# A change to a kernel

A Trainium2 kernel in raw Bass. Each change is traced through the code before it is run; then its result is given, and at the end why.

## The inputs

From the reference program:

~~~python
kernel_name = 'mk_adj_resnorm_d4_adj_128_6c685b'
~~~

The reference program's inputs, by name, type and shape:

~~~text
x: float32 [16, 1024, 128]
adj: float32 [16, 1024, 1024]
nodemask: int32 [16, 1024]
L0_gnn_U: float32 [128, 128]
L1_gnn_Wv: float32 [128, 128]
L1_gnn_bv: float32 [128]
L1_gnn_Wk: float32 [128, 128]
L1_gnn_bk: float32 [128]
L1_gnn_Wq: float32 [128, 128]
L1_gnn_bq: float32 [128]
L2_gnn_W: float32 [128, 128]
L2_gnn_a: float32 [4, 64]
L3_gnn_Wr1: float32 [128, 128]
L3_gnn_Wx1: float32 [128, 128]
L3_gnn_b1: float32 [128]
L3_gnn_g1: float32 [128]
L3_gnn_be1: float32 [128]
L3_gnn_Wr2: float32 [128, 128]
L3_gnn_Wx2: float32 [128, 128]
L3_gnn_b2: float32 [128]
L3_gnn_g2: float32 [128]
L3_gnn_be2: float32 [128]
L3_gnn_Wr3: float32 [128, 128]
L3_gnn_Wx3: float32 [128, 128]
L3_gnn_b3: float32 [128]
L3_gnn_g3: float32 [128]
L3_gnn_be3: float32 [128]
L3_gnn_Wl: float32 [384, 128]
L3_gnn_bl: float32 [128]
~~~

## The kernel

This version passes the check below. Parts that the changes do not touch are left out, as marked.

~~~python
from contextlib import ExitStack
import concourse.bass as bass
from concourse import mybir
G, N, D = 16, 1024, 128
P = 128
T = N // P
HALF = N // 2
HEADS = 4
DH = D // HEADS
EPS = 1e-5
BIG = 9.0e15
CLAMP = 9.0e13
SLOPE = 0.2
W32 = 32
CH = N // W32
QB = 2
GROUP = 4 * QB
MAGIC = 8388608.0
USES_START = ["xt", "y", "agg", "agg"]
def uses_of(first=False, last=False):
    u = ["x1t", "q", "k", "v", "s", "s"] + ([] if first else ["x3t"])
    for i in range(T):
        u += ["t"] + (["s"] if i + 2 < T else []) + ["o"]
    u += ([] if last else ["xt", "y"]) + ["x2t", "wh", "wh", "sj"] + ([] if last else ["agg", "agg"])
    return u + ["qa", "sj", "qa", "sj", "qa", "sj", "qa"]
USES = uses_of()
RING = 3
HEAD_SLOT = 3
PLAN = (2, 1, 1, 1, 1, 1, 1, 2, 1, 1, 0, 2, 2, 2, 2)
PLAN_LATE = (0, 0, 0, 0, 0, 0, 0, 0, 0, 2, 2, 4, 4, 4, 4)
# ... lines 31 to 45 stand in the diff
    f32, bf16, f16 = mybir.dt.float32, mybir.dt.bfloat16, mybir.dt.float16
    u8, i32 = mybir.dt.uint8, mybir.dt.int32
    ALU, ACT, AX = mybir.AluOpType, mybir.ActivationFunctionType, mybir.AxisListType
    V, A, PE, GP = nc.vector, nc.scalar, nc.tensor, nc.gpsimd
    x, adj, mask_rows, U0, Wv, bv, Wk, bk, Wq, bq, W2, a2 = S.inputs_0_to_2
    dilated, x3_dram, h_dram = S.dilated, S.x3_dram, S.h_dram
    ident, ident16, row0, eps_t = S.ident, S.ident16, S.row0, S.eps_t
    ctx = ExitStack()
    with ctx:
        def sb(name, shape, dt):
            return ctx.enter_context(nc.sbuf_tensor(name, shape, dt))
        def sem(name):
            return ctx.enter_context(nc.semaphore(name))
        bigI = sb("bigI", [P, P], bf16)
        ones0 = sb("ones0", [P, P], bf16)
        negbig = sb("negbig", [P, HALF], bf16)
# ... lines 62 to 68 left out
        adjb = [sb(f"adj{i}", [P, T, N], bf16) for i in range(2)]
        xns = [sb(f"xn{i}", [P, T, D], f32) for i in range(2)]
        xTs = [sb(f"xT{i}", [P, N], f32) for i in range(2)]
        pN = sb("pN", [P, 2, N], f32)
        wload = pN[:, 0, 0:4 * D].rearrange("p (i d) -> p i d", i=4)
        pT_qa = sb("pT_qa", [P, HEADS * T * 66], f32)
        pT = pT_qa[:, 0:2 * N].rearrange("p (i j c) -> p i j c", i=2, j=T)
        qa = pT_qa[:, :].rearrange("p (h t c) -> p h t c", h=HEADS, t=T)
        qT = sb("qT", [P, N], f32)
        kT = sb("kT", [P, N], f32)
        y3 = pN[:, :, :].rearrange("p i c -> p (i c)").bitcast(bf16)[:, 0:3 * T * (D + 1)]\
            .rearrange("p (s t c) -> p s t c", s=3, t=T)
        y_rest = kT[:, :].rearrange("p (t c) -> p t c", t=T)
        agg = qT[:, :].rearrange("p (t c) -> p t c", t=T)
# ... lines 83 to 87 left out
        rden = sb("rden", [P, T], f32)
# ... lines 89 to 91 left out
        mv = sb("mv", [P, T, 2], f32)
        std = sb("std", [P, T], f32)
        shift = sb("shift", [P, T], f32)
# ... lines 95 to 103 left out
        bias = sb("bias", [P, QB, CH], f32)
# ... lines 105 to 116 left out
        num, even_up, big, first, last, after = (small[:, i, :] for i in range(6))
# ... lines 118 to 129 left out
        ps = ctx.enter_context(nc.psum_tensor("ps", [P, SLOTS, N], f32))
# ... lines 131 to 137 left out
        full = {k: sem(f"{k}_in_psum") for k in counts(USES)}
        read = {k: sem(f"{k}_read") for k in counts(USES)}
        s_adj = [sem(f"adj{i}_loaded") for i in range(2)]
        s_x = [sem(f"x{i}_loaded") for i in range(2)]
        s_parts = sem("y_parts_ready")
# ... lines 143 to 145 left out
        s_shift = sem("shift_ready")
# ... lines 147 to 166 left out
        cn = counts(USES)
        def done(b, kind, i=0):
# ... lines 169 to 173 left out
        def nth(b, kind_count, i=0):
            return b * kind_count + (i + 1)
        block = ctx.enter_context(nc.Block())
        @block.sync
        def _(sp):
# ... lines 179 to 191 left out
            def graph(b, par, last=False, more=True):
                sp.wait_ge(s_xn, norm(b, 2, last))
                sp.dma_start(x3_dram[b].rearrange("(t p) d -> p t d", p=P), xns[par][:, :, :]).then_inc(s_xnst, 16)
                sp.wait_ge(read["x3t"], nth(b, 1))
                sp.dma_start(h_dram[0, b], xTs[par][:, :]).then_inc(s_hT, 16)
                if more:
                    sp.wait_ge(s_xnst, nth(b, 16, 15))
                    load(b + 2, par)
            def store_dilation(half):
                sp.wait_ge(s_dil, half + 1)
# ... lines 202 to 224 left out
        def _(gp):
# ... lines 226 to 234 left out
            gp.drain()
# ... lines 236 to 240 left out
            gp.drain()
            for q in range(4):
# ... lines 243 to 245 left out
                gp.drain()
# ... lines 247 to 249 left out
                gp.drain()
            GP.tensor_copy(ident16[:, :], ident[:, :])
            GP.tensor_scalar(bigI[:, :], ident[:, :], BIG, None, ALU.mult)
            gp.drain().then_inc(s_const, 1)
            def wait(semaphore, value):
                gp.wait_ge(semaphore, value)
                gp.sem_inc(s_turn, 1)
            def load_adj(b, par, first_one=False):
                if not first_one:
                    gp.wait_ge(s_used, (b - 1) * TILES2)
                gp.dma_start(adjb[par][:, :, :], adj[b].rearrange("(t p) c -> p t c", p=P)).then_inc(s_adj[par], 16)
            def load_dilation(half):
                for q in range(4):
                    for g in range(QB):
# ... lines 264 to 266 left out
                        gp.dma_start(mrow_i[32 * q:32 * q + 32, g, :], mask_rows[b]).then_inc(s_M, 16)
            def graph(b, par, more=True, second_half=False):
                for i in range(T):
                    wait(read["s"], done(b, "s", i))
                    GP.tensor_scalar(pN[:, i % 2, :], pN[:, i % 2, :], 1.0, None, ALU.min)
                    gp.drain().then_inc(s_clamped, 1)
                if second_half:
                    wait(s_Mst, 16 * GROUP)
                    load_dilation(1)
                wait(s_smax, nth(b, 1))
                GP.partition_all_reduce(gmax[:, :], smax[:, :], P, bass.bass_isa.ReduceOp.max).then_inc(s_gmax, 1)
                for h in range(HEADS):
                    for i in range(TP):
                        wait(s_sgn, nth(b, TILES2, T * h + i))
                        GP.tensor_tensor(sgn[:, i, :], sgn[:, i, :], adjb[par][:, i, :], ALU.mult)
                        gp.drain().then_inc(s_ind, 1)
                if more:
                    load_adj(b + 2, par)
# ... lines 285 to 298 left out
        def _(pe):
# ... lines 300 to 305 left out
            PE.matmul(ps[:, 1, 0:2 * HEADS], wt[:, 3, :], ablk[:, :], start=True, stop=True).then_inc(s_wa, 1)
            pe.wait_ge(s_wac, 1)
            def ring(b, uses, before):
                at = [0]
                def slot():
                    n = at[0]
                    at[0] += 1
                    if n >= RING:
                        pe.wait_ge(read[uses[n - RING]], done(b, uses[n - RING], number(uses, n - RING)))
                    elif before == USES_START:
                        pe.wait_ge(read["agg"], 2)
                    elif before:
                        m = max(m for m in range(len(before)) if m % RING == n)
                        pe.wait_ge(read[before[m]], done(b - 1, before[m], number(before, m)))
                    return ps[:, n % RING, :]
                return slot
            def transposes(slot, kind, src):
                o = slot()
                for t in range(T):
                    ins = PE.transpose(o[:, P * t:P * t + P], src[:, t, :], ident[:, :])
                ins.then_inc(full[kind], 1)
            def x_times_u(b, par, slot):
# ... lines 328 to 331 left out
                for t in range(T):
                    ins = PE.matmul(o[:, P * t:P * t + P], xTs[par][:, P * t:P * t + P], u0[:, :], start=True, stop=True)
                ins.then_inc(full["y"], 1)
            def aggregate(b, par, slot):
                pe.wait_ge(s_adj[par], half_of(b, par))
                pe.wait_ge(s_parts, nth(b, 1))
                for i in range(T):
                    if i % 4 == 0:
                        o = slot()
                    r = 256 * (i % 4)
                    for j in range(T):
                        w = adjb[par][:, j, P * i:P * i + P]
                        PE.matmul(o[:, r:r + 129], w, y3[:, 0, j, :], start=(j == 0), stop=False)
                        PE.matmul(o[:, r:r + 128], w, y3[:, 1, j, 0:D], start=False, stop=False)
                        ins = PE.matmul(o[:, r:r + 128], w, y3[:, 2, j, 0:D], start=False, stop=(j == T - 1))
                    if i % 4 == 3:
                        ins.then_inc(full["agg"], 1)
            def graph(b, par, before=USES, last=False):
                first = before == USES_START
                uses = uses_of(first, last)
# ... lines 352 to 355 left out
                for kind, w in (("q", 2), ("k", 1)):
                    o = slot()
                    pe.wait_ge(read["x1t"], nth(b, 1))
                    for c in range(2):
                        ins = PE.matmul(o[:, HALF * c:HALF * c + HALF], wt[:, w, :], xT[:, HALF * c:HALF * c + HALF],
# ... lines 361 to 363 left out
                for t in range(T):
                    PE.matmul(o[:, P * t:P * t + P], xT[:, P * t:P * t + P], wt[:, 0, :], start=True, stop=False)
                    ins = PE.matmul(o[:, P * t:P * t + P], row0[:, :], bvrow[:, :], start=False, stop=True)
# ... lines 367 to 477 left out
                def slot(kind):
                    n = uses.index(kind, at[0])
                    at[0] = n + 1
                    act.wait_ge(full[kind], done(b, kind, number(uses, n)))
                    return ps[:, n % RING, :]
# ... lines 483 to 591 left out
        def _(v):
# ... lines 593 to 712 left out
            def ring(b, uses):
                at = [0]
                def slot(kind):
                    n = uses.index(kind, at[0])
                    at[0] = n + 1
                    v.wait_ge(full[kind], done(b, kind, number(uses, n)))
                    return ps[:, n % RING, :]
# ... lines 720 to 728 left out
            def scale_and_shift(count):
                v.wait_ge(s_std, count)
# ... lines 731 to 733 left out
                v.drain().then_inc(s_shift, 1)
            def y_parts(slot):
# ... lines 736 to 739 left out
                V.tensor_tensor(y_rest, y, y3[:, 0, :, 0:D], ALU.subtract).then_inc(read["y"], 1)
# ... lines 741 to 745 left out
                V.tensor_copy(y3[:, 2, :, 0:D], y_rest).then_inc(s_parts, 1)
            def degrees(slot, c):
                a = slot("agg").rearrange("p (t d) -> p t d", t=4)
                V.reciprocal(odn[:, 4 * c:4 * c + 4], a[:, :, D]).then_inc(s_aggd, 1)
            def add_aggregate(b, xn):
                v.wait_ge(read["agg"], nth(b, 2, 1))
                V.tensor_tensor(xn[:, :, :], xn[:, :, :], agg, ALU.add)
            def graph(b, par, t0, plan=PLAN, first=False, last=False):
                pieces = [p for s in range(4) for p in dilation_pieces(t0 + s)]
                uses = uses_of(first, last)
# ... lines 756 to 768 left out
                def row_max(i):
                    V.reduce_max(mx[:, 0, i:i + 1], slot("s"), AX.X)
                    v.drain()
                    V.tensor_scalar(mx[:, 1, i:i + 1], mx[:, 0, i:i + 1], CLAMP, -1.0, ALU.min, ALU.mult).then_inc(s_nmx, 1)
                uses_of_o = [n for n, kind in enumerate(uses) if kind == "o"]
                def add_attended(i):
                    v.wait_ge(full["o"], done(b, "o", i))
# ... lines 776 to 794 left out
                v.wait_ge(read["wh"], nth(b, cn["wh"], 1))
# ... lines 796 to 818 left out
                def mask(h):
                    for i in range(TP, T):
                        v.wait_ge(s_sgn, nth(b, TILES2, T * h + i))
                        V.tensor_tensor(sgn[:, i, :], sgn[:, i, :], adjb[par][:, i, :], ALU.mult).then_inc(s_indv, 1)
                def combine(h):
                    v.wait_ge(s_used, nth(b, TILES2, T * h + T - 1))
                    o = ps[:, HEAD_SLOT, :].rearrange("p (t d) -> p t d", t=T)
                    v.wait_ge(read["qa"], done(b, "qa", h))
# ... lines 827 to 856 left out
            def start_half(half):
                v.wait_ge(s_M, 32 * GROUP * (half + 1))
# ... lines 859 to 873 left out
            with v.Fori(1, G // 4) as pair:
                for par in range(2):
                    graph(pair * 2 + par, par, pair * 8 + 4 * par)
# ... lines 877 to 879 left out
            with v.Fori(1, G // 4 - 1) as pair:
                for par in range(2):
                    graph(pair * 2 + (GROUP + par), par, pair * 8 + 4 * par)
            graph(G - 2, 0, CH - 8)
            graph(G - 1, 1, CH - 4, plan=PLAN_LAST, last=True)
            scale_and_shift(norm(G - 1, 2, True))
            v.drain().then_inc(s_dil, 1)
def layer_3(nc, S):
    f32, bf16, u8, i32 = mybir.dt.float32, mybir.dt.bfloat16, mybir.dt.uint8, mybir.dt.int32
    ALU, ACT, AX = mybir.AluOpType, mybir.ActivationFunctionType, mybir.AxisListType
    V, A, PE, GP = nc.vector, nc.scalar, nc.tensor, nc.gpsimd
    mask_tiles, blocks, Wl, bl = S.inputs_3
    ident, ident16, row0, eps_t = S.ident, S.ident16, S.row0, S.eps_t
    L = len(blocks)
    ctx = ExitStack()
    with ctx:
        def sb(name, shape, dt):
            return ctx.enter_context(nc.sbuf_tensor(name, shape, dt))
        def sem(name):
            return ctx.enter_context(nc.semaphore(name))
        wrx = sb("wrx", [P, L, 2 * D], f32)
        wrx_s = sb("wrx_s", [P, 2 * D], f32)
        wl = sb("wl", [P, L, D], f32)
        wl_s = sb("wl_s", [P, L, D], f32)
        brow = sb("brow", [P, L + 1, 2 * D], f32)
        gb = sb("gb", [P, L, 2], f32)
        crow = sb("crow", [P, 2 * D], f32)
        blrow = sb("blrow", [P, D], f32)
        mask_i = sb("mask_i", [P, G, T], i32)
        mf = sb("mf", [P, G, T], f32)
        ad = [sb(f"ad{i}", [P, T, N], bf16) for i in range(2)]
        adt = [sb(f"adt{i}", [P, T, N], bf16) for i in range(2)]
# ... lines 912 to 925 stand in the diff
        xo = [sb(f"xo{i}", [P, T, D], f32) for i in range(2)]
# ... lines 927 to 944 stand in the diff
        s_bns = sem("bn_std_ready")
        s_beta = sem("beta_ready")
        s_crow = sem("crow_in_psum")
        s_crowc = sem("crow_copied")
        s_pin = [sem(f"final{i}_loaded") for i in range(2)]
        s_pp = sem("projection_in_psum")
# ... lines 951 to 956 stand in the diff
            return g * count + (i + 1)
        def even(g, par):
            return g * 8 + (16 - 8 * par)
        def each_graph(eng, body):
            body(0, 0, True)
            body(1, 1, True)
# ... lines 963 to 968 stand in the diff
            sp.dma_start(mask_i[:, :, :], mask_tiles).then_inc(s_w, 16)
            for l, (Wr, Wx, b, g, be) in enumerate(blocks):
                sp.dma_start(wrx[:, l, 0:D], Wr).then_inc(s_w, 16)
                sp.dma_start(wrx[:, l, D:2 * D], Wx).then_inc(s_w, 16)
                sp.dma_start(wl[:, l, :], Wl[D * l:D * l + D, :]).then_inc(s_w, 16)
                sp.dma_start(gb[:, l, 0:1], g.rearrange("(d o) -> d o", o=1)).then_inc(s_w, 16)
                sp.dma_start(gb[:, l, 1:2], be.rearrange("(d o) -> d o", o=1)).then_inc(s_w, 16)
            sp.wait_ge(S.zeroed, 1)
            for l, (Wr, Wx, b, g, be) in enumerate(blocks):
                sp.dma_start(brow[0:1, l, D:2 * D], b.rearrange("(o d) -> o d", o=1)).then_inc(s_w, 16)
            sp.dma_start(brow[0:1, L, 0:D], bl.rearrange("(o d) -> o d", o=1)).then_inc(s_w, 16)
            for l in range(L):
# ... lines 981 to 1011 stand in the diff
                if not peeled:
                    final_store(b - 2, par)
            def final_store(b, par):
                sp.wait_ge(s_out, nth(b, 1))
                sp.dma_start(S.out[b].rearrange("(t p) d -> p t d", p=P), xo[par][:, :, :]).then_inc(s_st[par], 16)
            each_graph(sp, final)
            for par in range(2):
                final_store(G - 2 + par, par)
            for par in range(2):
                sp.wait_ge(s_st[par], 8 * G)
# ... lines 1022 to 1183 stand in the diff
                    V.reciprocal(nrm[:, :], nrm[:, :])
                    v.drain()
# ... lines 1186 to 1198 stand in the diff
                v.drain()
                V.tensor_tensor(bn[:, 4:5], bn[:, 0:1], bn[:, 0:1], ALU.mult)
                v.drain()
                V.tensor_tensor(bn[:, 2:3], bn[:, 1:2], bn[:, 4:5], ALU.subtract)
                v.drain().then_inc(s_bnv, 1)
                v.wait_ge(s_bns, l + 1)
                V.reciprocal(bn[:, 5:6], bn[:, 3:4])
                v.drain()
                V.tensor_tensor(bn[:, 5:6], bn[:, 5:6], gb[:, l, 0:1], ALU.mult)
                v.drain()
                V.tensor_tensor(bn[:, 6:7], bn[:, 0:1], bn[:, 5:6], ALU.mult)
                v.drain()
                V.tensor_tensor(bn[:, 6:7], gb[:, l, 1:2], bn[:, 6:7], ALU.subtract)
                v.drain()
                V.tensor_copy(betas[:, l, :], bn[:, 6:7].broadcast_to([P, P]))
                V.tensor_scalar(wl_s[:, l, :], wl[:, l, :], bn[:, 5:6], None, ALU.mult)
# ... lines 1215 to 1243 stand in the diff
                for t in range(T):
# ... lines 1245 to 1255 stand in the diff
    S.dilated = nc.dram_tensor("dilated", [G, N, N], u8, kind="Internal").ap()
    S.adt_dram = nc.dram_tensor("adt_dram", [G, P, T, N], bf16, kind="Internal").ap()
    S.x3_dram = nc.dram_tensor("x3_dram", [G, N, D], f32, kind="Internal").ap()
    S.h_dram = nc.dram_tensor("h_dram", [4, G, D, N], f32, kind="Internal").ap()
    with ExitStack() as ctx:
        S.ident = ctx.enter_context(nc.sbuf_tensor("ident", [P, P], f32))
        S.ident16 = ctx.enter_context(nc.sbuf_tensor("ident16", [P, P], bf16))
        S.row0 = ctx.enter_context(nc.sbuf_tensor("row0", [P, P], f32))
        S.eps_t = ctx.enter_context(nc.sbuf_tensor("eps_t", [P, 1], f32))
        S.zeroed = ctx.enter_context(nc.semaphore("bias_rows_zeroed"))
        layers_0_to_2(nc, S)
        layer_3(nc, S)
# ... lines 1268 to 1271 left out
def kernel(**inputs):
# ... lines 1273 to 1278 left out
    def give(name, a):
        arrays[name] = a
        ap[name] = nc.dram_tensor(name, a.shape, mybir.dt.from_np(a.dtype), kind="ExternalInput").ap()
# ... lines 1282 to 1288 left out
    out = nc.dram_tensor("out", (G, N, D), mybir.dt.float32, kind="ExternalOutput").ap()
    S = SimpleNamespace(out=out)
    S.inputs_0_to_2 = [ap[n] for n in ["x", "adj", "mask_rows"] + _NAMES[3:12]]
    S.inputs_3 = (ap["mask_tiles"], [[ap[f"L3_gnn_{w}{l}"] for w in ("Wr", "Wx", "b", "g", "be")] for l in (1, 2, 3)],
                  ap["L3_gnn_Wl"], ap["L3_gnn_bl"])
# ... lines 1294 to 1296 left out
~~~

## The check

Each version is built for the chip and then run in the instruction-level simulator with its race detector on. The run must end, and the outputs must be finite and agree with the reference within bounds. A version can fail by a data race, a semaphore race, a deadlock, NaN or inf, wrong values, a read of memory that it has not written, or a refusal by the build. The simulator fills memory that was never written with NaN and refuses most reads of bytes that still belong to an earlier tile.

## Change 1, to the kernel above

~~~diff
--- before.py
+++ after.py
@@ -31,15 +31,9 @@
 PLAN_LAST = PLAN[:9] + (3, 2, 2, 2)
 TILES2 = HEADS * T
 TP = 4
-USES_SAGE = ["adt"] * T + ["yz", "yz", "agg", "agg", "rt"]
-USES_SAGE_LATER = ["yz", "yz", "agg", "agg", "rt"]
 SLOTS = 4
 def counts(uses):
     return {kind: uses.count(kind) for kind in uses}
-def earlier_use(uses, n, slots=SLOTS):
-    if n >= slots:
-        return n - slots, False
-    return max(m for m in range(len(uses)) if m % slots == n % slots), True
 def number(uses, n):
     return uses[:n].count(uses[n])
 def layers_0_to_2(nc, S):
@@ -912,14 +906,18 @@
         hin = [sb(f"hin{i}", [P, L, N], f32) for i in range(2)]
         hout = [sb(f"hout{i}", [P, N], f32) for i in range(2)]
         rest = sb("rest3", [P, T, D], f32)
-        z = sb("z", [P, T, D], f32)
-        sq = sb("sq", [P, T, D], f32)
+        z = [sb(f"z{i}", [P, T, D], f32) for i in range(2)]
         junk = sb("junk", [P, N], f32)
-        y3 = sb("y33", [P, 3, T, D + 1], bf16)
+        y3 = [sb(f"y3{i}", [P, 3, T, D + 1], bf16) for i in range(2)]
+        ones3 = sb("ones3", [P, P], bf16)
+        crow3 = sb("crow3", [P, 2 * D], bf16)
+        crow16 = sb("crow16", [P, 3, 2 * D], bf16)
+        mcol = sb("mcol", [P, T], f32)
+        shift = sb("shift3", [P, T], f32)
         rden = sb("rden3", [P, T], f32)
         ss = sb("ss", [P, T], f32)
         nrm = sb("nrm", [P, T], f32)
-        sums = sb("sums", [P, 2, G], f32)
+        sums = sb("sums", [P, 2, 2 * G], f32)
         bn = sb("bn", [P, 8], f32)
         betas = sb("betas", [P, L, P], f32)
         x3 = [sb(f"x3{i}", [P, T, D], f32) for i in range(2)]
@@ -927,18 +925,31 @@
         stats = sb("stats3", [P, T, 6], f32)
         mv = sb("mv3", [P, T, 2], f32)
         std = sb("std3", [P, T], f32)
-        ps = ctx.enter_context(nc.psum_tensor("ps3", [P, SLOTS, N], f32))
-        cn = counts(USES_SAGE)
-        full = {k: sem(f"sage_{k}_in_psum") for k in cn}
-        read = {k: sem(f"sage_{k}_read") for k in cn}
+        ps = ctx.enter_context(nc.psum_tensor("ps3", [P, 4 * N], f32))
+        GROUPS = 3
+        RT_AT = 7 * HALF
+        def agg_at(i):
+            return HALF * (4 + i // 3) + (D + 1) * (i % 3)
+        def yz(c):
+            return ps[:, N * c:N * c + N].rearrange("p (t d) -> p t d", t=4)
+        full = {k: sem(f"sage_{k}_in_psum") for k in ("adt", "yz", "agg", "rt")}
+        s_adt_a = sem("adt_copied_by_scalar")
+        s_adt_v = sem("adt_copied_by_vector")
+        read_yz_a = sem("z_read")
+        read_yz_v = sem("y_read")
+        read_agg = sem("aggregate_read")
+        read_rt = sem("r_read")
         s_w = sem("sage_weights_loaded")
         s_ad = [sem(f"dilated{i}_loaded") for i in range(2)]
         s_adt = [sem(f"adt{i}_loaded") for i in range(2)]
         s_adts = [sem(f"adt{i}_stored") for i in range(2)]
         s_hin = [sem(f"h{i}_loaded") for i in range(2)]
         s_hs = [sem(f"h{i}_stored") for i in range(2)]
-        s_parts = sem("sage_y_parts_ready")
-        s_ss = sem("squares_summed")
+        s_y0 = sem("y_part_0_ready")
+        s_y1 = sem("y_part_1_ready")
+        s_y2 = sem("y_part_2_ready")
+        s_rest = sem("y_rest_ready")
+        s_z = sem("z_ready")
         s_nrm = sem("norms_ready")
         s_r = sem("r_ready")
         s_bnv = sem("bn_variance_ready")
@@ -951,6 +962,8 @@
         s_pr = sem("projection_read")
         s_var = sem("final_variance_ready")
         s_std = sem("final_std_ready")
+        s_read = sem("x3_read")
+        s_shift = sem("final_shift_ready")
         s_out = sem("out_ready")
         s_st = [sem(f"out{i}_stored") for i in range(2)]
         def nth(g, count, i=0):
@@ -963,6 +976,21 @@
             with eng.Fori(1, G // 2) as pair:
                 for par in range(2):
                     body(pair * 2 + par, par, False)
+        def pipelined(eng, body):
+            body(0, 0, start=True)
+            body(1, 1)
+            with eng.Fori(1, G // 2 - 1) as pair:
+                for par in range(2):
+                    body(pair * 2 + par, par)
+            body(G - 2, 0)
+            body(G - 1, 1, last=True)
+        def adt_tiles(eng, copy, b, par, start, which, done):
+            if not (isinstance(b, int) and b < 2):
+                eng.wait_ge(s_adts[par], even(b - 2, par))
+                eng.wait_ge(full["agg"], (b - 1) * GROUPS)
+            for j in range(which, T, 2):
+                eng.wait_ge(full["adt"], nth(b, T, j))
+                copy(adt[par][:, j, :], ps[:, N * which:N * which + N]).then_inc(done, 1)
         block = ctx.enter_context(nc.Block())
         @block.sync
         def _(sp):
@@ -981,31 +1009,29 @@
                 def graph(b, par, peeled):
                     g = b + l * G
                     if l > 0:
-                        sp.wait_ge(full["agg"], (g - 1) * cn["agg"])
-                        sp.dma_start(adt[par][:, :, :], S.adt_dram[b]).then_inc(s_adt[par], 16)
+                        sp.wait_ge(s_hs[par], even(g - G, par))
                     if l > 0 or not peeled:
-                        sp.wait_ge(full["yz"], (g - 1) * cn["yz"])
+                        sp.wait_ge(full["yz"], (g - 1) * 2)
                     sp.dma_start(hin[par][:, 0, :], S.h_dram[l, b]).then_inc(s_hin[par], 16)
                     if not peeled:
                         store(g - 2, b - 2, par)
                 def store(g, b, par):
                     if l == 0:
-                        sp.wait_ge(read["adt"], nth(g, cn["adt"], T - 1))
+                        sp.wait_ge(s_adt_a, nth(g, T // 2, T // 2 - 1))
+                        sp.wait_ge(s_adt_v, nth(g, T // 2, T // 2 - 1))
                         sp.dma_start(S.adt_dram[b], adt[par][:, :, :]).then_inc(s_adts[par], 16)
-                    sp.wait_ge(read["rt"], nth(g, 1))
+                    sp.wait_ge(read_rt, nth(g, 2, 1))
                     sp.dma_start(S.h_dram[l + 1, b], hout[par][:, :]).then_inc(s_hs[par], 16)
                 each_graph(sp, graph)
                 for par in range(2):
                     store(l * G + G - 2 + par, G - 2 + par, par)
-                for par in range(2):
-                    sp.wait_ge(s_hs[par], 8 * G * (l + 1))
-                    sp.wait_ge(s_adts[par], 8 * G)
             def final(b, par, peeled):
                 if not peeled:
                     sp.wait_ge(s_pp, b - 1)
-                    sp.wait_ge(s_out, b - 1)
+                    sp.wait_ge(s_read, b - 1)
                 else:
-                    sp.wait_ge(full["yz"], L * G * cn["yz"])
+                    sp.wait_ge(s_hs[par], even(L * G - 2 + par, par))
+                    sp.wait_ge(full["yz"], L * G * 2)
                 for l in range(L):
                     sp.dma_start(hin[par][:, l, :], S.h_dram[l + 1, b]).then_inc(s_pin[par], 16)
                 sp.dma_start(x3[par][:, :, :], S.x3_dram[b].rearrange("(t p) d -> p t d", p=P)).then_inc(s_pin[par], 16)
@@ -1022,162 +1048,239 @@
         @block.gpsimd
         def _(gp):
             GP.memset(brow[:, :, :], 0.0)
+            GP.memset(ones3[:, :], 0.0)
+            GP.memset(crow3[:, :], 0.0)
+            gp.drain()
+            for s in range(3):
+                GP.memset(ones3[32 * s:32 * s + 1, :], 1.0)
             gp.drain().then_inc(S.zeroed, 1)
             def graph(b, par, peeled):
                 if not peeled:
-                    gp.wait_ge(full["adt"], (b - 1) * cn["adt"])
+                    gp.wait_ge(full["adt"], (b - 1) * T)
                 gp.dma_start(ad[par][:, :, :], S.dilated[b].rearrange("(t p) c -> p t c", p=P)).then_inc(s_ad[par], 16)
             each_graph(gp, graph)
+            for l in range(1, L):
+                def later(b, par, peeled):
+                    gp.wait_ge(full["agg"], (b + (l * G - 1)) * GROUPS)
+                    gp.dma_start(adt[par][:, :, :], S.adt_dram[b]).then_inc(s_adt[par], 16)
+                if l == 1:
+                    for par in range(2):
+                        gp.wait_ge(s_adts[par], 8 * G)
+                each_graph(gp, later)
         @block.tensor
         def _(pe):
             pe.wait_ge(s_w, 16 * (1 + 5 * L + L + 1))
-            PE.matmul(ps[:, 0, 0:2 * D], row0[:, :], brow[:, 0, :], start=True, stop=True).then_inc(s_crow, 1)
+            pe.wait_ge(S.zeroed, 1)
+            PE.matmul(ps[:, 0:2 * D], row0[:, :], brow[:, 0, :], start=True, stop=True).then_inc(s_crow, 1)
             pe.wait_ge(s_crowc, 1)
             for l in range(L):
-                uses = USES_SAGE if l == 0 else USES_SAGE_LATER
-                def graph(b, par, peeled):
+                def transform(b, par, start):
                     g = b + l * G
-                    at = [0]
-                    def slot():
-                        n = at[0]
-                        at[0] += 1
-                        m, before = earlier_use(uses, n)
-                        kind = uses[m]
-                        if not before:
-                            pe.wait_ge(read[kind], nth(g, cn[kind], number(uses, m)))
-                        elif not (isinstance(b, int) and b == 0):
-                            pe.wait_ge(read[kind], nth(g - 1, cn[kind], number(uses, m)))
-                        return ps[:, slot_of(n), :]
-                    def slot_of(n):
-                        return n % SLOTS
                     if l == 0:
                         pe.wait_ge(s_ad[par], even(b, par))
                         for j in range(T):
-                            o = slot()
+                            if j >= 2:
+                                pe.wait_ge((s_adt_a, s_adt_v)[j % 2], nth(b, T // 2, j // 2 - 1))
+                            elif not start:
+                                pe.wait_ge(read_yz_a, nth(b - 1, 2, j))
+                                pe.wait_ge(read_yz_v, nth(b - 1, 2, j))
                             for i in range(T):
-                                ins = PE.matmul(o[:, P * i:P * i + P], ad[par][:, i, P * j:P * j + P], ident16[:, :],
-                                                start=True, stop=True)
+                                ins = PE.matmul(ps[:, (j % 2) * N + P * i:(j % 2) * N + P * i + P],
+                                                ad[par][:, i, P * j:P * j + P], ident16[:, :], start=True, stop=True)
                             ins.then_inc(full["adt"], 1)
                     pe.wait_ge(s_hin[par], even(g, par))
                     w = wrx[:, 0, :] if l == 0 else wrx_s[:, :]
-                    for t in range(T):
-                        if t % 4 == 0:
-                            o = slot()
-                        r = 256 * (t % 4)
-                        ins = PE.matmul(o[:, r:r + 256], hin[par][:, 0, P * t:P * t + P], w, start=True, stop=True)
-                        if t % 4 == 3:
-                            ins.then_inc(full["yz"], 1)
-                    if l == 0:
-                        pe.wait_ge(read["adt"], nth(b, cn["adt"], T - 1))
-                    else:
-                        pe.wait_ge(s_adt[par], even(b + (l - 1) * G, par))
-                    for i in range(T):
-                        if i % 4 == 0:
-                            o = slot()
+                    for c in range(2):
+                        if l == 0:
+                            pe.wait_ge((s_adt_a, s_adt_v)[c], nth(b, T // 2, T // 2 - 1))
+                        else:
+                            pe.wait_ge(read_yz_a, nth(g - 1, 2, c))
+                            pe.wait_ge(read_yz_v, nth(g - 1, 2, c))
+                        for t in range(4 * c, 4 * c + 4):
+                            o = ps[:, 2 * D * t:2 * D * t + 2 * D]
+                            PE.matmul(o, hin[par][:, 0, P * t:P * t + P], w, start=True, stop=False)
+                            ins = PE.matmul(o, ones3[:, :], crow3[:, :], start=False, stop=True)
+                        ins.then_inc(full["yz"], 1)
+                def transpose_half(b, par, half):
+                    g = b + l * G
+                    pe.wait_ge(s_r, nth(g, 1))
+                    if half == 1:
+                        pe.wait_ge(read_rt, nth(g, 2, 0))
+                    elif not (l == 0 and isinstance(b, int) and b == 0):
+                        pe.wait_ge(read_rt, g * 2)
+                    for t in range(4):
+                        ins = PE.transpose(ps[:, RT_AT + P * t:RT_AT + P * t + P], z[par][:, 4 * half + t, :], ident[:, :])
+                    ins.then_inc(full["rt"], 1)
+                def aggregate(b, par, tiles, start):
+                    g = b + l * G
+                    for i in tiles:
                         if i == 0:
-                            pe.wait_ge(s_parts, nth(g, 1))
-                        r = 256 * (i % 4)
+                            pe.wait_ge(s_y2, nth(g, 1))
+                            if l == 0:
+                                pe.wait_ge(s_adt_a, nth(b, T // 2, T // 2 - 1))
+                                pe.wait_ge(s_adt_v, nth(b, T // 2, T // 2 - 1))
+                            else:
+                                pe.wait_ge(s_adt[par], even(b + (l - 1) * G, par))
+                        if i % 3 == 0 and not (l == 0 and start):
+                            pe.wait_ge(read_agg, nth(g - 1, GROUPS, i // 3))
+                        r = agg_at(i)
                         for j in range(T):
                             wj = adt[par][:, j, P * i:P * i + P]
-                            PE.matmul(o[:, r:r + 129], wj, y3[:, 0, j, :], start=(j == 0), stop=False)
-                            PE.matmul(o[:, r:r + 128], wj, y3[:, 1, j, 0:D], start=False, stop=False)
-                            ins = PE.matmul(o[:, r:r + 128], wj, y3[:, 2, j, 0:D], start=False, stop=(j == T - 1))
-                        if i % 4 == 3:
+                            PE.matmul(ps[:, r:r + 129], wj, y3[par][:, 0, j, :], start=(j == 0), stop=False)
+                            PE.matmul(ps[:, r:r + 128], wj, y3[par][:, 1, j, 0:D], start=False, stop=False)
+                            ins = PE.matmul(ps[:, r:r + 128], wj, y3[par][:, 2, j, 0:D], start=False, stop=(j == T - 1))
+                        if i % 3 == 2 or i == T - 1:
                             ins.then_inc(full["agg"], 1)
-                    o = slot()
-                    pe.wait_ge(s_r, nth(g, 1))
-                    for t in range(T):
-                        ins = PE.transpose(o[:, P * t:P * t + P], z[:, t, :], ident[:, :])
-                    ins.then_inc(full["rt"], 1)
-                each_graph(pe, graph)
+                def graph(b, par, start=False, last=False):
+                    if not last:
+                        transform(b + 1, 1 - par, False)
+                    if not start:
+                        transpose_half(b - 1, 1 - par, 0)
+                    aggregate(b, par, range(3), start)
+                    if not start:
+                        transpose_half(b - 1, 1 - par, 1)
+                    aggregate(b, par, range(3, T), start)
+                transform(0, 0, True)
+                pipelined(pe, graph)
+                for half in range(2):
+                    transpose_half(G - 1, 1, half)
                 pe.wait_ge(s_beta, l + 1)
                 if l < L - 1:
-                    PE.matmul(ps[:, 0, 0:2 * D], betas[:, l, :], wrx[:, l + 1, :], start=True, stop=False)
-                    PE.matmul(ps[:, 0, 0:2 * D], row0[:, :], brow[:, l + 1, :], start=False, stop=True).then_inc(s_crow, 1)
+                    PE.matmul(ps[:, 0:2 * D], betas[:, l, :], wrx[:, l + 1, :], start=True, stop=False)
+                    PE.matmul(ps[:, 0:2 * D], row0[:, :], brow[:, l + 1, :], start=False, stop=True).then_inc(s_crow, 1)
                 else:
                     for m in range(L):
-                        PE.matmul(ps[:, 0, 0:D], betas[:, m, :], wl[:, m, :], start=(m == 0), stop=(m == L - 1))
-                    PE.matmul(ps[:, 1, 0:D], row0[:, :], brow[:, L, 0:D], start=True, stop=True).then_inc(s_crow, 1)
+                        PE.matmul(ps[:, 0:D], betas[:, m, :], wl[:, m, :], start=(m == 0), stop=(m == L - 1))
+                    PE.matmul(ps[:, N:N + D], row0[:, :], brow[:, L, 0:D], start=True, stop=True).then_inc(s_crow, 1)
                 pe.wait_ge(s_crowc, l + 2)
             def final(b, par, peeled):
                 pe.wait_ge(s_pin[par], even(b, par) * (L + 1))
                 if not peeled:
                     pe.wait_ge(s_pr, b - 1)
                 for t in range(T):
+                    o = ps[:, N * par + P * t:N * par + P * t + P]
                     for l in range(L):
-                        ins = PE.matmul(ps[:, par, P * t:P * t + P], hin[par][:, l, P * t:P * t + P], wl_s[:, l, :],
-                                        start=(l == 0), stop=(l == L - 1))
+                        PE.matmul(o, hin[par][:, l, P * t:P * t + P], wl_s[:, l, :], start=(l == 0), stop=False)
+                    ins = PE.matmul(o, ones3[:, :], crow3[:, 0:D], start=False, stop=True)
                 ins.then_inc(s_pp, 1)
             each_graph(pe, final)
         @block.scalar
         def _(act):
             for l in range(L):
-                uses = USES_SAGE if l == 0 else USES_SAGE_LATER
-                def graph(b, par, peeled):
+                def rounded(b, par, start):
                     g = b + l * G
                     if l == 0:
-                        if not peeled:
-                            act.wait_ge(s_adts[par], even(b - 2, par))
-                        for j in range(T):
-                            act.wait_ge(full["adt"], nth(b, cn["adt"], j))
-                            A.copy(adt[par][:, j, :], ps[:, j % SLOTS, :]).then_inc(read["adt"], 1)
-                    act.wait_ge(s_ss, nth(g, 1))
+                        adt_tiles(act, A.copy, b, par, start, 0, s_adt_a)
+                    if not (l == 0 and isinstance(b, int) and b < 2):
+                        act.wait_ge(full["agg"], (g - 1) * GROUPS)
+                    for c in range(2):
+                        act.wait_ge(full["yz"], nth(g, 2, c))
+                        A.copy(y3[par][:, 0, 4 * c:4 * c + 4, 0:D], yz(c)[:, :, 0:D]).then_inc(s_y0, 1)
+                def evacuated(b, par):
+                    g = b + l * G
+                    for c in range(2):
+                        act.wait_ge(read_yz_v, nth(g, 2, c))
+                        A.copy(z[par][:, 4 * c:4 * c + 4, :], yz(c)[:, :, D:2 * D]).then_inc(read_yz_a, 1)
+                    act.wait_ge(s_rest, nth(g, 2, 0))
+                    A.copy(y3[par][:, 1, :, 0:D], rest[:, :, :]).then_inc(s_y1, 1)
+                    act.wait_ge(s_rest, nth(g, 2, 1))
+                    A.copy(y3[par][:, 2, :, 0:D], rest[:, :, :]).then_inc(s_y2, 1)
+                def h_half(b, par, half, start=False):
+                    g = b + l * G
+                    if half == 0 and not (l == 0 and start):
+                        act.wait_ge(s_hs[par], even(g - 2, par))
+                    act.wait_ge(full["rt"], nth(g, 2, half))
+                    o = ps[:, RT_AT:RT_AT + HALF]
+                    at = bass.ds(b * 2 + half, 1)
+                    A.activation(hout[par][:, HALF * half:HALF * half + HALF], o, ACT.Copy, accum_out=sums[:, 0, at])
+                    A.activation(junk[:, 0:HALF], o, ACT.Square, accum_out=sums[:, 1, at])
+                    act.drain().then_inc(read_rt, 1)
+                def norms(b, par):
+                    g = b + l * G
+                    act.wait_ge(s_z, nth(g, 1))
+                    for t in range(T):
+                        A.activation(junk[:, P * t:P * t + P], z[par][:, t, :], ACT.Square, accum_out=ss[:, t:t + 1])
+                    act.drain()
                     A.activation(nrm[:, :], ss[:, :], ACT.Sqrt).then_inc(s_nrm, 1)
-                    if l > 0 or not peeled:
-                        act.wait_ge(s_hs[par], even(g - 2, par))
-                    act.wait_ge(full["rt"], nth(g, 1))
-                    o = ps[:, (len(uses) - 1) % SLOTS, :]
-                    A.activation(hout[par][:, :], o, ACT.Copy, accum_out=sums[:, 0, bass.ds(b, 1)])
-                    A.activation(junk[:, :], o, ACT.Square, accum_out=sums[:, 1, bass.ds(b, 1)])
-                    act.drain().then_inc(read["rt"], 1)
-                each_graph(act, graph)
+                def graph(b, par, start=False, last=False):
+                    if not last:
+                        rounded(b + 1, 1 - par, False)
+                    if not start:
+                        h_half(b - 1, 1 - par, 0, start=isinstance(b, int) and b < 3)
+                    if not start:
+                        h_half(b - 1, 1 - par, 1)
+                    if not last:
+                        evacuated(b + 1, 1 - par)
+                    norms(b, par)
+                rounded(0, 0, True)
+                evacuated(0, 0)
+                pipelined(act, graph)
+                for half in range(2):
+                    h_half(G - 1, 1, half)
                 act.wait_ge(s_bnv, l + 1)
                 A.activation(bn[:, 3:4], bn[:, 2:3], ACT.Sqrt, bias=eps_t[:, 0:1]).then_inc(s_bns, 1)
             def final(b, par, peeled):
                 act.wait_ge(s_var, nth(b, 1))
                 A.activation(std[:, :], mv[:, :, 1], ACT.Sqrt, bias=eps_t[:, 0:1]).then_inc(s_std, 1)
+                act.wait_ge(s_shift, nth(b, 1))
+                for t in range(T):
+                    A.activation(xo[par][:, t, :], xo[par][:, t, :], ACT.Identity, bias=shift[:, t:t + 1],
+                                 scale=rden[:, t:t + 1])
+                act.drain().then_inc(s_out, 1)
             each_graph(act, final)
         @block.vector
         def _(v):
-            V.memset(y3[:, 0, :, D:D + 1], 1.0)
+            for par in range(2):
+                V.memset(y3[par][:, 0, :, D:D + 1], 1.0)
             v.wait_ge(s_w, 16 * (1 + 5 * L + L + 1))
             V.tensor_copy(mf[:, :, :], mask_i[:, :, :])
-            v.wait_ge(s_crow, 1)
-            V.tensor_copy(crow[:, :], ps[:, 0, 0:2 * D])
-            v.drain().then_inc(s_crowc, 1)
+            def crow_parts(n, count):
+                v.wait_ge(s_crow, count)
+                for s in range(3):
+                    o = ps[:, 0:n] if s == 0 else crow[:, 0:n]
+                    V.tensor_copy(crow16[:, s, 0:n], o)
+                    v.drain()
+                    V.tensor_copy(crow3[32 * s:32 * s + 1, 0:n], crow16[32 * s:32 * s + 1, s, 0:n])
+                    if s < 2:
+                        V.tensor_tensor(crow[:, 0:n], o, crow16[:, s, 0:n], ALU.subtract)
+                    v.drain()
+            v.wait_ge(S.zeroed, 1)
+            crow_parts(2 * D, 1)
+            v.sem_inc(s_crowc, 1)
             for l in range(L):
-                uses = USES_SAGE if l == 0 else USES_SAGE_LATER
-                yz0, agg0 = uses.index("yz"), uses.index("agg")
-                def graph(b, par, peeled):
+                def remainders(b, par, start):
                     g = b + l * G
+                    if l == 0:
+                        adt_tiles(v, V.tensor_copy, b, par, start, 1, s_adt_v)
+                    if not (l == 0 and start):
+                        v.wait_ge(s_y2, g)
                     for c in range(2):
-                        v.wait_ge(full["yz"], nth(g, cn["yz"], c))
-                        o = ps[:, (yz0 + c) % SLOTS, :].rearrange("p (t d) -> p t d", t=4)
-                        rows = slice(4 * c, 4 * c + 4)
-                        V.tensor_tensor(rest[:, rows, :], o[:, :, 0:D], crow[:, 0:D].unsqueeze(1).broadcast_to([P, 4, D]), ALU.add)
-                        V.tensor_tensor(z[:, rows, :], o[:, :, D:2 * D], crow[:, D:2 * D].unsqueeze(1).broadcast_to([P, 4, D]), ALU.add)
-                        v.drain().then_inc(read["yz"], 1)
-                    for s in range(3):
-                        V.tensor_copy(y3[:, s, :, 0:D], rest[:, :, :])
+                        v.wait_ge(s_y0, nth(g, 2, c))
+                        V.tensor_tensor(rest[:, 4 * c:4 * c + 4, :], yz(c)[:, :, 0:D], y3[par][:, 0, 4 * c:4 * c + 4, 0:D],
+                                        ALU.subtract).then_inc(read_yz_v, 1)
+                    v.drain().then_inc(s_rest, 1)
+                    v.wait_ge(s_y1, nth(g, 1))
+                    V.tensor_tensor(rest[:, :, :], rest[:, :, :], y3[par][:, 1, :, 0:D], ALU.subtract)
+                    v.drain().then_inc(s_rest, 1)
+                def graph(b, par, start=False, last=False):
+                    g = b + l * G
+                    if not last:
+                        remainders(b + 1, 1 - par, False)
+                    v.wait_ge(read_yz_a, nth(g, 2, 1))
+                    for k in range(GROUPS):
+                        tiles = range(3 * k, min(3 * k + 3, T))
+                        v.wait_ge(full["agg"], nth(g, GROUPS, k))
+                        deg = ps[:, agg_at(3 * k):agg_at(3 * k) + 129 * len(tiles)].rearrange("p (t d) -> p t d", d=129)
+                        some = rden[:, tiles[0]:tiles[-1] + 1]
+                        V.tensor_scalar(some, deg[:, :, D], 1.0, None, ALU.max)
                         v.drain()
-                        if s < 2:
-                            V.tensor_tensor(rest[:, :, :], rest[:, :, :], y3[:, s, :, 0:D], ALU.subtract)
-                            v.drain()
-                    v.sem_inc(s_parts, 1)
-                    for c in range(2):
-                        v.wait_ge(full["agg"], nth(g, cn["agg"], c))
-                        o = ps[:, (agg0 + c) % SLOTS, :].rearrange("p (t d) -> p t d", t=4)
-                        V.tensor_scalar(rden[:, 4 * c:4 * c + 4], o[:, :, D], 1.0, None, ALU.max)
+                        V.reciprocal(some, some)
                         v.drain()
-                        V.reciprocal(rden[:, 4 * c:4 * c + 4], rden[:, 4 * c:4 * c + 4])
-                        v.drain()
-                        for t in range(4):
-                            m = 4 * c + t
-                            V.scalar_tensor_tensor(z[:, m, :], o[:, t, 0:D], rden[:, m:m + 1], z[:, m, :], ALU.mult, ALU.add)
-                        v.drain().then_inc(read["agg"], 1)
-                    V.tensor_tensor(sq[:, :, :], z[:, :, :], z[:, :, :], ALU.mult)
-                    v.drain()
-                    V.tensor_reduce(ss[:, :], sq[:, :, :], AX.X, ALU.add).then_inc(s_ss, 1)
+                        for t in tiles:
+                            V.scalar_tensor_tensor(z[par][:, t, :], ps[:, agg_at(t):agg_at(t) + D], rden[:, t:t + 1],
+                                                   z[par][:, t, :], ALU.mult, ALU.add)
+                        v.drain().then_inc(read_agg, 1)
+                    v.sem_inc(s_z, 1)
                     v.wait_ge(s_nrm, nth(g, 1))
                     V.tensor_scalar(nrm[:, :], nrm[:, :], 1e-12, None, ALU.max)
                     v.drain()
@@ -1186,13 +1289,11 @@
                     V.tensor_tensor(nrm[:, :], nrm[:, :], mf[:, bass.ds(b, 1), :].rearrange("p o t -> p (o t)"), ALU.mult)
                     v.drain()
                     for t in range(T):
-                        V.tensor_scalar(z[:, t, :], z[:, t, :], nrm[:, t:t + 1], 0.0, ALU.mult, ALU.max)
+                        V.tensor_scalar(z[par][:, t, :], z[par][:, t, :], nrm[:, t:t + 1], 0.0, ALU.mult, ALU.max)
                     v.drain().then_inc(s_r, 1)
-                def graph_in_order(b, par, peeled):
-                    graph(b, par, peeled)
-                    v.wait_ge(full["rt"], nth(b + l * G, 1))
-                each_graph(v, graph_in_order)
-                v.wait_ge(read["rt"], (l + 1) * G)
+                remainders(0, 0, True)
+                pipelined(v, graph)
+                v.wait_ge(read_rt, (l + 1) * G * 2)
                 V.tensor_reduce(bn[:, 0:2], sums[:, :, :], AX.X, ALU.add)
                 v.drain()
                 V.tensor_scalar(bn[:, 0:2], bn[:, 0:2], 1.0 / (G * N), None, ALU.mult)
@@ -1215,29 +1316,25 @@
                 if l < L - 1:
                     V.tensor_scalar(wrx_s[:, :], wrx[:, l + 1, :], bn[:, 5:6], None, ALU.mult)
                 v.drain().then_inc(s_beta, 1)
-                v.wait_ge(s_crow, l + 2)
-                V.tensor_copy(crow[:, 0:2 * D if l < L - 1 else D], ps[:, 0, 0:2 * D if l < L - 1 else D])
+                crow_parts(2 * D if l < L - 1 else D, l + 2)
                 if l == L - 1:
-                    V.tensor_copy(blrow[:, :], ps[:, 1, 0:D])
+                    V.tensor_copy(blrow[:, :], ps[:, N:N + D])
                 v.drain().then_inc(s_crowc, 1)
             def final(b, par, peeled):
                 xf = xo[par]
-                m = mf[:, bass.ds(b, 1), :].rearrange("p o t -> p (o t)").unsqueeze(2).broadcast_to([P, T, D])
+                V.tensor_copy(mcol[:, :], mf[:, bass.ds(b, 1), :].rearrange("p o t -> p (o t)"))
+                v.drain()
                 if not peeled:
                     v.wait_ge(s_st[par], even(b - 2, par))
                 v.wait_ge(s_pp, nth(b, 1))
                 v.wait_ge(s_pin[par], even(b, par) * (L + 1))
-                V.tensor_tensor(xf[:, :, :], ps[:, par, :].rearrange("p (t d) -> p t d", t=T),
-                                crow[:, 0:D].unsqueeze(1).broadcast_to([P, T, D]), ALU.add)
+                for t in range(T):
+                    V.scalar_tensor_tensor(xf[:, t, :], ps[:, N * par + P * t:N * par + P * t + P], mcol[:, t:t + 1],
+                                           blrow[:, :], ALU.mult, ALU.add)
                 v.drain().then_inc(s_pr, 1)
-                V.tensor_tensor(xf[:, :, :], xf[:, :, :], m, ALU.mult)
-                v.drain()
-                V.tensor_tensor(xf[:, :, :], xf[:, :, :], blrow[:, :].unsqueeze(1).broadcast_to([P, T, D]), ALU.add)
-                v.drain()
-                V.tensor_tensor(xf[:, :, :], xf[:, :, :], m, ALU.mult)
-                v.drain()
-                V.tensor_tensor(xf[:, :, :], xf[:, :, :], x3[par][:, :, :], ALU.add)
-                v.drain()
+                for t in range(T):
+                    V.scalar_tensor_tensor(xf[:, t, :], xf[:, t, :], mcol[:, t:t + 1], x3[par][:, t, :], ALU.mult, ALU.add)
+                v.drain().then_inc(s_read, 1)
                 for t in range(T):
                     V.bn_stats(stats[:, t, :], xf[:, t, :])
                 v.drain()
@@ -1245,11 +1342,12 @@
                     V.bn_aggr(mv[:, t, :], stats[:, t, :])
                 v.drain().then_inc(s_var, 1)
                 v.wait_ge(s_std, nth(b, 1))
+                if not (isinstance(b, int) and b == 0):
+                    v.wait_ge(s_out, b)
                 V.reciprocal(rden[:, :], std[:, :])
                 v.drain()
-                for t in range(T):
-                    V.tensor_scalar(xf[:, t, :], xf[:, t, :], mv[:, t, 0:1], rden[:, t:t + 1], ALU.subtract, ALU.mult)
-                v.drain().then_inc(s_out, 1)
+                V.scalar_tensor_tensor(shift[:, :], mv[:, :, 0], -1.0, rden[:, :], ALU.mult, ALU.mult)
+                v.drain().then_inc(s_shift, 1)
             each_graph(v, final)
 def build(nc, S):
     f32, bf16, u8 = mybir.dt.float32, mybir.dt.bfloat16, mybir.dt.uint8
~~~

### Trace

1. The hunks in order.
   - The constants `USES_SAGE*` and `earlier_use` go; `counts`, `number` and `SLOTS` stay.
   - `z` and `y3` become pairs. `ones3`, `crow3`, `crow16`, `mcol` and `shift` are new, and `sums` has 2G columns.
   - `ps3` is flat. Banks 0-3 hold yz and adt tiles, banks 4-6 agg, bank 7 rt. Semaphores split by reader.
   - `pipelined` and `adt_tiles` are new.
   - The sync queue stops loading `adt`, and per-layer store waits go. The pool queue loads `adt` instead.
   - PE, scalar and vector bodies are skewed by one graph.
   - The final layer norm moves to scalar, with `s_read` and `s_shift`.

2. PSUM layout. Is any group across a bank? `agg_at(i)` = 512*(4+i//3)+129*(i%3); three tiles take 387 columns, under 512. `RT_AT` = 3584 is the start of bank 7, with four 128-column transposes. `yz(c)` covers banks 2c and 2c+1. Tiles sharing a bank run one after another, so a `start` clears bits only for finished groups, and bits are not data. No crossing.

3. Bias through PE. `ones3` has ones in rows 0, 32, 64. `crow_parts` puts the three bf16 parts of crow in those rows of `crow3`. Crow is the same on every partition, because row0 and betas broadcast it. Each part is drained before it is read. Zero fill: pool memsets both, drains, and raises `S.zeroed`; PE and vector both wait for it. The sum is crow to about 24 bits. In `final`, `ps*m + blrow`, then `*m + x3`, equals the old chain.

4. Loop trips. `pipelined` runs 0, 1, then pair 1..6 (b = 2..13), then 14, 15. Transforms run 0, then 1..15. Transposes run 0..14, with 15 after the loop. Each occurs once.

5. PE transform, layer 0. Tile j=0 of b waits `read_yz_a` and `read_yz_v` at 2(b-1)+1, and j=1 at 2(b-1)+2, so the previous yz halves are read. Tiles j≥2 wait the copy of j-2. For yz half c, `s_adt_a` or `s_adt_v` must be 4b+4. In layers 1 and 2 both yz readers of g-1 are awaited. First trip with `start` has only the crow matmul before it, closed by `s_crowc`.

6. Do scalar and vector ever read one bank together? Scalar rounds yz(c), raises `s_y0`; vector then subtracts and raises `read_yz_v`; only then does `evacuated` read yz(c). While vector is in c=1, scalar is in c=0. Adt copies use banks 0-1 against 2-3. `h_half` is alone in bank 7. No collision.

7. `rest` and `y3`. Vector writes rest after `s_y2 >= g`; scalar copies part 1 after `s_rest` 2g+1; vector waits `s_y1` and subtracts; scalar copies part 2 after 2g+2. `rounded` waits `full["agg"] >= (g-1)*3`, so aggregate g-2, the last reader of y3[par], is done. At g=2 that is 3, at g=16 it is 45. The ones column is vector's memset, drained before the first `s_rest`, and PE's `s_y2` follows it.

8. Aggregate. `full["agg"]` rises at i=2, 5, 7, three per graph, equal to `GROUPS`. PE waits `read_agg` at 3(g-1)+i//3+1 on entering each bank. Vector's last `deg` view is 258 columns, matching tiles 6 and 7.

9. Does `z` get overwritten early? `evacuated(b+1)` writes z[1-par], last read by transposes of b-1. Scalar has passed `h_half(b-1, 1)`, which waited `full["rt"]` 2(b-1)+2. Norms read z after `s_z`; vector rescales after `s_nrm`. Junk and ss are separated by drains.

10. Deadlock, graph(1). PE: transform(2), rt(0,0), agg(1) tiles 0-2, rt(0,1), the rest. Scalar: rounded(2), h(0,0), h(0,1), evacuated(2), norms(1). Vector: remainders(2), then agg(1). Vector stalls on `s_y1`=3 until scalar passes h(0,1), which needs PE's agg(1) tiles 0-2. Those need `s_y2`=2 (graph 0) and `read_agg` 1 (graph 0). It clears. `read_yz_v` is raised before the stall, so `evacuated(2)` is free.

11. Sync queue. In graph(2) it loads hin(2) after yz 2, then stores adt(0) before waiting `read_rt` 2. Scalar's rounded(2) needs only the adt store. hin(3) comes after `read_rt` 2, reached in graph(1), while transform(3) is in PE's graph(2). No cycle. The middle trip g=18 waits `s_hs[0]` 32, yz 34; both are reachable.

12. `h_half` at b=2 in the loop: b is no int, so `s_hs[1] >= even(-1, 1)` = -8+8 = 0, which is met. At b=3 it is 16, store 0. For graph 15 it is 112, seven stores. Each next store on a parity follows that wait, so increments of two stores cannot mix. The same holds for `s_adts`, awaited before the copies of b.

13. Cross-layer DRAM. The old end-of-layer waits are gone. hin loads now wait `s_hs[par] >= even(g-G, par)`. Pool waits both `s_adts` at 128 = 8 stores × 16 before any reload, then `full["agg"] >= (g-1)*3` per load, so adt[par] is free. PE waits `s_adt[par]` at 16 for its first use. In `final`, `even(46,0)` = 384 and `even(47,1)` = 384, which are 24 stores each, and yz 96. This closes.

14. Batch norm. Vector waits `read_rt` 32(l+1); `sums` is indexed 2b+half over 0..31, all written, then reduced. wrx_s and crow3 are rewritten after every yz matmul has finished, since PE completes in order and vector has seen agg of graph 15.

15. Final norm. Vector waits `s_out >= b` before rewriting rden and shift, and scalar waits `s_shift`. x*rden - mean*rden is the old result. x3 reload waits `s_read`, hin reload `s_pp`, xo rewrite `s_st`. In final(2), sync loads, then stores 0 on `s_out` 1, and vector's `s_st[0]` 16 follows. No cycle.

16. Operands: pool touches SBUF only; each vector op has at most one PSUM tensor; DMA touches no PSUM. Scalar's fp32 bias and scale are [P,1]. SBUF growth is about 13 KiB on a sum near 160 KiB.

17. Nothing found fails. The riskiest access is the pool queue's reload of `adt` from DRAM, closed by `gp.wait_ge(s_adts[par], 8 * G)` with `gp.wait_ge(full["agg"], ...)`. A remaining doubt is the zero-valued register wait in step 12. Forecast: the version passes.

Verdict before the run: it passes the check (chance of passing: 86 in 100).

### Result

The version passed the check.

## Why change 1 passed

A near version failed with a data race:

~~~text
RaceCondition: Single-core race (core 0)
WRITE(adt0) without proper synchronization with prior op READ(adt0) that updates adt0_stored to 128, but this WRITE only waited on adt0_stored >= 112. Both are SDMA packets (numbered per (queue, engine) ring, over the whole run, in the order their producers registered them): prior is packets on HWDGE queue of SP (qSPDynamicHW) engines 0,1,2,3,4,5,6,7,8,9,10,11,12,13,14,15 (#144 on engine 0); current is packets on SWDGE queue 0 (qPoolDynamic) engines 0,1,2,3,4,5,6,7,8,9,10,11,12,13,14,15 (#64 on engine 0): different DMA queues, and nothing but a waited semaphore orders packets across queues. Re [cut]
[cut]
~~~

From that version to this one:

~~~diff
--- before.py
+++ after.py
@@ -1063,6 +1063,8 @@
                 def later(b, par, peeled):
                     gp.wait_ge(full["agg"], (b + (l * G - 1)) * GROUPS)
-                    gp.wait_ge(s_adts[par], even(b, par))
                     gp.dma_start(adt[par][:, :, :], S.adt_dram[b]).then_inc(s_adt[par], 16)
+                if l == 1:
+                    for par in range(2):
+                        gp.wait_ge(s_adts[par], 8 * G)
                 each_graph(gp, later)
         @block.tensor
~~~

The place that could most easily have broken is the reload of `adt[par]`, now issued on the Pool queue while the layer 0 stores of the same buffer run on SP. For `l` = 1 and `b` = 0, `gp.wait_ge(full["agg"], ...)` asks for 45. That proves aggregate 14 has read `adt[0]`, but not that the store of graph 14 has. The copies for graph 14 waited only for `even(12, 0)` = 112, and the eighth even store brings `s_adts[0]` to 128. `gp.wait_ge(s_adts[par], 8 * G)` closes this: 128 on both parities, before any reload.

The near version waited per load for `even(b, par)`, which is 16 at `b` = 0. That covers the DRAM data being loaded, but not the last reader of the destination. Its message names that pair: a READ of `adt0` that updates `adt0_stored` to 128, against a Pool-queue WRITE known only past 112. The 112 likely arrives through the PE and scalar waits, so the write is likely the load for `b` = 0. The message states the deciding rule, that only a waited semaphore orders packets across queues; the DMA skill page agrees. The removed SP waits had held this at the end of each layer.

On a chip. No chip run of this version is shown, and a pass in the simulator leaves that open.

The trace in hindsight. The forecast was right. Step 13 decided it: both `s_adts` at 128, "8 stores × 16 before any reload", then the `full["agg"]` wait. It did not spell out that `full["agg"]` alone leaves the store of graph 14 open. Step 16 is false in "SBUF growth is about 13 KiB": the second `y3` adds 6192 bytes, `crow16` 1536, `crow3` 512, `ones3` 256, `sums` 128, `mcol` and `shift` 64, and the second `z` is offset by the removed `sq`, giving 8688 bytes, about 8.5 KiB. The other counts hold on recount, among them 45, 34, 112 and 384. The result settles, for the checker, the doubt of steps 12 and 17 about a register wait whose value is 0.

To carry over. When a reload of a buffer moves to another DMA queue and end-of-layer waits go, check it against the last store that reads the buffer as well as the store that wrote the DRAM data: here 128, where `even(b, par)` gives 16 at `b` = 0.
